# A change to a kernel

A Trainium2 kernel in Tile for eight cores. Each change is traced through the code before it is run; then its result is given, and at the end why.

## The inputs

The reference program's inputs, by name, type and shape, before any split over the cores:

~~~text
x: bfloat16 [2708, 512]
adj: bfloat16 [2708, 2708]
L1_gnn_Wks: bfloat16 [8, 512, 64]
L1_gnn_Wqs: bfloat16 [8, 512, 64]
L1_gnn_Wvs: bfloat16 [8, 512, 64]
L1_gnn_Wo: bfloat16 [8, 64, 512]
L2_gnn_W1: bfloat16 [512, 512]
L2_gnn_b1: bfloat16 [512]
L2_gnn_W3: bfloat16 [512, 512]
L2_gnn_b3: bfloat16 [512]
L2_gnn_Wf: bfloat16 [512, 512]
L2_gnn_bf: bfloat16 [512]
L3_gnn_W: bfloat16 [512, 512]
L3_gnn_b: bfloat16 [512]
~~~

## The kernel

This version passes the check below.

~~~python
from concourse import mybir
import concourse.bass as bass
from concourse.masks import make_identity
A = mybir.ActivationFunctionType
O = mybir.AluOpType
X = mybir.AxisListType
BF = mybir.dt.bfloat16
F32 = mybir.dt.float32
N = 2708
D = 512
T3 = 3
R = 339
NC = 8
P = 115
QO = (0, 112, 224)
QW = (112, 112, 115)
NB = 22
TB = ((0, 7), (7, 14), (14, 22))
CP = 352
NE = 5
W2 = NC * CP
RP = 340
GRP = [list(range(8))]
ET = mybir.EngineType
SUM_MIN, SUM_MAX = 1e-30, 1e30
SYNC = mybir.DependencyInfo(mybir.DependencyClass.Sync, mybir.DependencyReason.DATA)
def input_shard_spec():
    return {}
def kernel(tc, ins, outs):
    with tc.sbuf_pool(name="sb", bufs=1) as sb, tc.psum_pool(name="ps", bufs=2) as pp:
        with tc.manual_schedule(engines={ET.PE, ET.Activation, ET.DVE, ET.Pool}):
            good, redo = body(tc, ins, outs, sb, pp)
        with tc.If(good < 128):
            redo()
def body(tc, ins, outs, sb, pp):
    nc = tc.nc
    out = outs[0]
    x, adj = ins["x"], ins["adj"]
    pid_s = nc.sync.partition_id()
    start_s = nc.sync.snap((pid_s >> 1) * 677 + (pid_s % 2) * 338).with_bounds(min_val=0, max_val=N - R)
    pid_v = nc.vector.partition_id()
    xo = sb.tile([P, T3, D], BF, name="xo")
    adjn = sb.tile([P, T3, W2], BF, name="adjn", tag="big")
    def cols(t):
        return slice(QO[t], QO[t] + QW[t])
    def zero_pads(flat):
        v = flat.rearrange("p (k c) -> p k c", c=2 * CP)
        nc.gpsimd.memset(v[:, :, R : CP + 1], 0.0)
        nc.gpsimd.memset(v[:, :, CP + R : 2 * CP], 0.0)
    def load_adj(dst, t):
        rows = adj[bass.ds(start_s + QO[t], P), :].rearrange("p (k c) -> p k c", k=4)
        dst = dst.rearrange("p (k c) -> p k c", k=4)
        return [
            nc.sync.dma_start(out=dst[:, :, 0:R], in_=rows[:, :, 0:R]),
            nc.sync.dma_start(out=dst[:, :, CP + 1 : CP + R], in_=rows[:, :, R : 2 * R - 1]),
        ]
    for t in range(T3):
        xr = x[bass.ds(start_s + QO[t], QW[t]), :]
        nc.sync.dma_start(out=xo[: QW[t], t, :], in_=xr)
    for t in range(T3):
        zero_pads(adjn[:, t, :])
    for t in range(2):
        load_adj(adjn[:, t, :], t)
    ones = sb.tile([128, 512], BF, name="ones")
    nc.vector.memset(ones[:], 1.0)
    ident = sb.tile([128, 128], BF, name="ident")
    make_identity(nc, ident[:])
    mhalf = sb.tile([P, 8], F32, name="mhalf")
    nc.vector.memset(mhalf[:], -0.5)
    act0 = sb.tile([P, 8], F32, name="act0")
    HW = 4 * P
    emall = sb.tile([128, NE, 2 * HW + 16], BF, name="em")
    em = [emall[:, i, :] for i in range(NE)]
    vx = [sb.tile([128, 4, 132], BF, name=f"vx{q}") for q in range(T3)]
    kT = sb.tile([128, T3, 4, 128], BF, name="kT")
    rec = sb.tile([P, T3, NC], F32, name="rec")
    rdeg0 = sb.tile([P, T3], F32, name="rdeg0")
    nc.gpsimd.memset(rec[:], 1.0)
    nc.gpsimd.memset(rdeg0[:], 1.0)
    for v in vx:
        nc.gpsimd.memset(v[:], 1.0)
    nc.gpsimd.memset(kT[:, 2], 0.0)
    nc.scalar.activation(act0[:], mhalf[:], A.Exp)
    def s_tile():
        return pp.tile([128, 2, 512], F32, name="s_ps", tag="s")
    def m_tile(k, shape=None, dt=F32):
        if k == "c":
            return c_tile(shape, dt)
        return pp.tile(shape or [128, 512], dt, name=f"m{k}_ps", tag=f"m{k}", bufs=1)
    def c_tile(shape=None, dt=F32):
        return pp.tile(shape or [128, 512], dt, name="c_ps", tag="c")
    warm = m_tile(0)
    def keep_warm(n, first=False):
        for i in range(n):
            nc.tensor.matmul(warm[:, 8:512], ones[:, 0:128], ones[:, 0:504], start=first and i == 0, stop=True, skip_group_check=True)
    keep_warm(14, True)
    h = [sb.tile([128, D], BF, name=f"h{q}") for q in range(T3)]
    nc.gpsimd.memset(h[2][96:128, :], 0.0)
    mv = sb.tile([P, T3, 2], F32, name="mv")
    rstd = sb.tile([P, T3, 2], F32, name="rstd")
    def ln_stats(src, t, shift=True):
        w = QW[t]
        st = sb.tile([P, 6], F32, name="st", tag="st", bufs=3)
        nc.vector.bn_stats(st[:w], src[:w, t, :])
        nc.vector.bn_aggr(mv[:w, t, :], st[:w])
        nc.vector.tensor_scalar(mv[:w, t, 1:2], mv[:w, t, 1:2], 1e-5, None, O.add)
        nc.gpsimd.tensor_tensor(rstd[:w, t, 0:1], mv[:w, t, 1:2], mhalf[:w, 0:1], O.pow)
        if shift:
            nc.gpsimd.tensor_scalar(rstd[:w, t, 1:2], mv[:w, t, 0:1], rstd[:w, t, 0:1], -1.0, O.mult, O.mult)
    def ln_dve(src, t):
        w = QW[t]
        nc.vector.tensor_scalar(h[t][:w], src[:w, t, :], mv[:w, t, 0:1], rstd[:w, t, 0:1], O.subtract, O.mult)
    def ln_act(src, t):
        w = QW[t]
        return nc.scalar.activation(h[t][:w], src[:w, t, :], A.Relu, bias=rstd[:w, t, 1:2], scale=rstd[:w, t, 0:1])
    def send(cc, k, dst, src, repeat="R p f -> S p R f"):
        inc = cc.remote_dma_broadcast_einops(dst, src, remote_sem=cc.sems[k], repeat=repeat)
        cc.wait_inc(cc.sems[k], inc, acquire=[dst])
    ROWS = "R b i f -> S (R i) b f"
    def nrows(q):
        return 16 * (TB[q][1] - TB[q][0])
    def send_rows(cc, q, dst, halves=(2,)):
        b0, b1 = TB[q]
        cuts = (b0, b0 + 4, b1) if q in halves else (b0, b1)
        for i in range(len(cuts) - 1):
            rows = h[q][16 * (cuts[i] - b0) : 16 * (cuts[i + 1] - b0), :]
            send(cc, q + i, dst[:, cuts[i] : cuts[i + 1], :], rows.rearrange_multi_partition("(b i) f -> b i f", i=16), ROWS)
    g1 = sb.tile([128, NB, D], BF, name="g1")
    g2 = sb.tile([128, NC * T3 * 528], BF, name="g2")
    vall = g2[:, 0 : NB * 528].rearrange("p (b c) -> p b c", b=NB)
    g2y = vall[:, :, 0:D]
    g2o = g2[:].rearrange("p (r t f) -> p r t f", r=NC, t=T3)
    maskn = sb.tile([128, T3, W2], BF, name="maskn")
    incT = sb.tile([128, NB, RP], BF, name="incT")
    adjT = sb.tile([128, NB, RP], BF, name="adjT")
    cnt = sb.tile([P, T3], F32, name="cnt")
    sv = sb.tile([P, T3], F32, name="sv")
    dsv = sb.tile([P, T3, P], BF, name="dsv")
    def count(t):
        nc.vector.tensor_scalar(maskn[:P, t, :], adjp[:, t, :], 0.0, 0.0, O.is_gt, O.add, accum_out=cnt[:, t : t + 1])
        nc.gpsimd.tensor_scalar(sv[:, t : t + 1], cnt[:, t : t + 1], 1e-24, None, O.max)
        nc.gpsimd.tensor_tensor(sv[:, t : t + 1], sv[:, t : t + 1], mhalf[:, 0:1], O.pow)
    def diag_s(t):
        nc.vector.tensor_scalar(dsv[:, t, :], ident[:P, :P], sv[:, t : t + 1], None, O.mult)
    adjp = sb.tile([P, T3, W2], BF, name="adjp", tag="late")
    def perm(t):
        nc.vector.tensor_copy(adjp[:, t, :].rearrange("p (b r i) -> p b r i", b=NB, r=NC), adjn[:, t, :].rearrange("p (r b i) -> p b r i", b=NB, r=NC))
    def key_block(rows, b):
        return rows[:, 128 * b : 128 * b + 128]
    slots = {}
    def tr_evict(k, dstT, eng):
        q, g = k // 3, k % 3
        tl = slots[k]
        cp = nc.scalar.copy if eng == "A" else nc.vector.tensor_copy
        w = QW[q]
        if g < 2:
            d = dstT[:, 8 * g : 8 * g + 8, cols(q)].rearrange("p (a b) c -> p a b c", a=2)
            cp(d, tl[:, :, 0 : 4 * w].rearrange("p a (b c) -> p a b c", b=4))
        else:
            for a, n in ((0, 4), (1, 2)):
                b0 = 8 * g + 4 * a
                cp(dstT[:, b0 : b0 + n, cols(q)], tl[a][:, 0 : n * w].rearrange("p (b c) -> p b c", b=n))
    def tr_mm(k, with_mask):
        q, g = k // 3, k % 3
        tl = slots[k]
        w = QW[q]
        for i in range(8 if g < 2 else 6):
            bank = tl[:, i // 4, :] if g < 2 else tl[i // 4]
            o = bank[:, (i % 4) * w : (i % 4 + 1) * w]
            if with_mask:
                nc.tensor.matmul(o, key_block(maskn[:w, q, :], 8 * g + i), dsv[:w, q, :w], start=False, stop=True, skip_group_check=True)
            else:
                nc.tensor.matmul(o, key_block(adjp[:w, q, :], 8 * g + i), ident[:w, :w], start=(i % 4 == 0), stop=True, skip_group_check=True)
    def tr_adj(k, eng):
        slots[k] = s_tile() if k % 3 < 2 else [c_tile(), c_tile()]
        tr_mm(k, False)
        tr_evict(k, adjT, eng)
    def tr_inc(k, eng):
        tr_mm(k, True)
        tr_evict(k, incT, eng)
    x1 = sb.tile([P, T3, D], F32, name="x1")
    rs = sb.tile([P, T3], F32, name="rs")
    svb = sb.tile([P, T3], BF, name="svb")
    def row_sum(t):
        scratch = emall[:P].rearrange("p n c -> p (n c)")[:, 0:W2]
        nc.scalar.activation(scratch, adjp[:, t, :], A.Copy, accum_out=rs[:, t : t + 1])
    def row_degree(t):
        nc.gpsimd.tensor_scalar(svb[:, t : t + 1], sv[:, t : t + 1], 1.0, None, O.mult)
        nc.gpsimd.tensor_scalar(sv[:, t : t + 1], svb[:, t : t + 1], 1.0, None, O.mult)
        nc.gpsimd.tensor_scalar(rdeg0[:, t : t + 1], cnt[:, t : t + 1], sv[:, t : t + 1], rs[:, t : t + 1], O.mult, O.add)
    lasts = []
    with tc.collective(replica_groups=GRP, shared_outs=[g1[:]], sems=3) as cc:
        for t in range(T3):
            ln_stats(xo, t)
        for t in range(T3):
            lasts.append(ln_act(xo, t))
            send_rows(cc, t, g1, ())
        perm(0)
        count(0)
        tr_adj(0, "A")
        tr_adj(1, "A")
        keep_warm(4)
        perm(1)
        diag_s(0)
        tr_inc(0, "A")
        count(1)
        nc.gpsimd.memset(emall[:, :, 6 * P - 18 :], 0.0)
        tr_adj(2, "D")
        tr_inc(1, "A")
        row_sum(0)
        row_degree(0)
        tr_adj(3, "A")
        tr_inc(2, "D")
        diag_s(1)
    def wdma(out_, in_, after):
        d = nc.sync.dma_start(out=out_, in_=in_)
        tc.add_manual_dep(d.ins, after.ins.name, SYNC, reason="loads behind the gathers")
    def load_wh(name, ap):
        w = sb.tile([128, 4, NC, 64], BF, name=name)
        for c in range(4):
            wdma(w[:, c], ap.rearrange("h (p c) k -> c p h k", c=4)[c], last_h)
        return w
    last_h = lasts[-1]
    wk = load_wh("wk", ins["L1_gnn_Wks"])
    wv = sb.tile([128, NC, 4, 64], BF, name="wv")
    wdma(wv[:].rearrange("p h c k -> p h (c k)"), ins["L1_gnn_Wvs"].rearrange("h (p c) k -> p h (c k)", c=4), last_h)
    for d in load_adj(adjn[:, 2, :], 2):
        tc.add_manual_dep(d.ins, last_h.ins.name, SYNC, reason="loads behind the gathers")
    wq = load_wh("wq", ins["L1_gnn_Wqs"])
    def late_weights(after):
        bvec = sb.tile([128, 2, 4], BF, name="bvec")
        brow = sb.tile([1, 2, D], BF, name="brow")
        b13 = sb.tile([128, 2, 4], F32, name="b13")
        ws = []
        aps = (
            ("wo", ins["L1_gnn_Wo"].rearrange("h k f -> (h k) f")),
            ("w1", ins["L2_gnn_W1"]), ("w3", ins["L2_gnn_W3"]), ("wf", ins["L2_gnn_Wf"]), ("wl", ins["L3_gnn_W"]),
        )
        late = sb.tile([128, len(aps), 4, D], BF, name="late", tag="late")
        for i, (name, ap) in enumerate(aps):
            w = late[:, i]
            wdma(w, ap.rearrange("(c p) f -> p c f", p=128), after)
            ws.append(w)
            if i == 0:
                wdma(bvec[:, 0, :], ins["L2_gnn_b1"].rearrange("(c p) -> p c", p=128), after)
                wdma(bvec[:, 1, :], ins["L2_gnn_b3"].rearrange("(c p) -> p c", p=128), after)
                wdma(brow[:, 0, :], ins["L2_gnn_bf"].rearrange("(o f) -> o f", o=1), after)
                wdma(brow[:, 1, :], ins["L3_gnn_b"].rearrange("(o f) -> o f", o=1), after)
        return ws, bvec, brow, b13
    mrow = sb.tile([P, T3], F32, name="mrow")
    dm = sb.tile([P, T3, P], BF, name="dm")
    dz = sb.tile([128, RP], BF, name="dz")
    id16 = sb.tile([128, 16], BF, name="id16")
    mb = sb.tile([128, RP], BF, name="mb")
    zb = sb.tile([128, RP], BF, name="zb")
    f0_ = sb.tile([P, W2 // 2], BF, name="f0", tag="e0", bufs=1)
    f1 = sb.tile([P, T3, W2 // 4], BF, name="f1", tag="th", bufs=1)
    def tie_rows(t):
        hw = W2 // 4
        v = f1[:, t, :]
        f0 = maskn[:P, 2, 0 : W2 // 2] if t == 2 else f0_[:]
        nc.vector.tensor_tensor(f0[:], adjp[:, t, 0 : W2 // 2], adjp[:, t, W2 // 2 :], O.max)
        yield
        nc.vector.tensor_tensor(v, f0[:, 0:hw], f0[:, hw:], O.max)
        yield
        nc.vector.tensor_tensor(v[:, 0:352], v[:, 0:352], v[:, 352:704], O.max)
        nc.vector.tensor_tensor(v[:, 0:176], v[:, 0:176], v[:, 176:352], O.max)
        yield
        nc.vector.tensor_reduce(mrow[:, t : t + 1], v[:, 0:176], X.X, O.max)
        nc.vector.tensor_scalar(mrow[:, t : t + 1], mrow[:, t : t + 1], 1.0, None, O.max)
        nc.vector.tensor_scalar(dm[:, t, :], ident[:P, :P], mrow[:, t : t + 1], None, O.mult)
    def tie_id():
        nc.vector.tensor_copy(id16[:], ident[:, bass.ds(nc.vector.snap(pid_v * 16), 16)])
    def tie_bcast(ts, k):
        pm = m_tile(k)
        for t in ts:
            nc.tensor.matmul(pm[:, cols(t)], ones[: QW[t], 0:128], dm[: QW[t], t, : QW[t]], start=(t == ts[0]), stop=True, skip_group_check=True)
        c = slice(QO[ts[0]], QO[ts[-1]] + QW[ts[-1]])
        nc.vector.tensor_copy(mb[:, c], pm[:, c])
        nc.vector.tensor_scalar(zb[:, c], mb[:, c], 1.0, None, O.is_equal)
        c = slice(c.start, c.stop - c.stop % 16)
        v = [z[:, c].rearrange("p (b i) -> p b i", i=16) for z in (dz, zb)]
        nc.vector.tensor_tensor(v[0], v[1], id16[:].unsqueeze(1).to_broadcast([128, (c.stop - c.start) // 16, 16]), O.mult)
        if ts[-1] == 2:
            nc.vector.tensor_tensor(dz[:, 336:R], zb[:, 336:R], id16[:, 0:3], O.mult)
    flatm = maskn[:].rearrange("p t f -> p (t f)")
    tT = [flatm[:, NB * QO[q] : NB * (QO[q] + QW[q])].rearrange("p (b c) -> p b c", b=NB) for q in range(T3)]
    def tie_mask(q, t):
        w, (b0, b1) = QW[q], TB[t]
        nc.vector.tensor_tensor(
            tT[q][:, b0:b1], adjT[:, b0:b1, cols(q)], mb[:, cols(q)].unsqueeze(1).to_broadcast([128, b1 - b0, w]), O.is_equal
        )
        if t == q:
            base = NB * QO[q] + b0 * w
            blk = flatm[:, base : base + 7 * (w + 16)].rearrange("p (b c) -> p b c", b=7)[:, :, 0:16]
            nc.vector.tensor_tensor(blk, blk, dz[:, QO[q] : QO[q] + 112].rearrange("p (b i) -> p b i", i=16), O.max)
            if q == 2:
                blk = tT[q][:, NB - 1, 112:115]
                nc.vector.tensor_tensor(blk, blk, dz[:, 336:R], O.max)
    qT = sb.tile([128, T3, 4, P], BF, name="qT")
    kall = sb.tile([128, T3, 4, NC * 128], BF, name="kall", tag="big")
    def rows_T(src, w, k, relu=False):
        pt = m_tile(k, [128, 4, 256], BF)
        hT = sb.tile([128, 4, P], BF, name="hT", tag="hT", bufs=2)
        for c in range(4):
            part = src[:, c::4] if relu else src[:, c * 128 : (c + 1) * 128]
            nc.tensor.matmul(pt[:, c, 0:w], part, ident[:w, :w], is_transpose=True, start=True, stop=True)
        if relu:
            nc.vector.tensor_scalar(hT[:, :, 0:w], pt[:, :, 0:w], 0.0, None, O.max)
        else:
            nc.vector.tensor_copy(hT[:, :, 0:w], pt[:, :, 0:w])
        return hT[:, :, 0:w]
    def l0_part(ps, q, a, b):
        for i in range(a, b):
            nc.tensor.matmul(ps[: QW[q], :], incT[:, i, cols(q)], g1[:, i, :], start=(i == 0), stop=(i == NB - 1))
    x1_keep = nc.dram_tensor("x1_keep", [P, T3, D], F32).ap()
    def l0_fin(ps, q):
        w = QW[q]
        nc.vector.reciprocal(rdeg0[:w, q : q + 1], rdeg0[:w, q : q + 1])
        nc.vector.scalar_tensor_tensor(x1[:w, q, :], ps[:w, :], rdeg0[:w, q : q + 1], xo[:w, q, :], O.mult, O.add)
        nc.sync.dma_start(out=x1_keep[:w, q, :], in_=x1[:w, q, :])
        ln_stats(x1, q, False)
    def proj_T(w, hT, k, done, cuts=(1,)):
        pk = m_tile(k)
        n = hT.shape[2]
        for j in range(4):
            for c in range(4):
                nc.tensor.matmul(
                    pk[:, j * n : (j + 1) * n], w[:, c, 2 * j : 2 * j + 2, :].rearrange("p h k -> p (h k)"), hT[:, c, :],
                    start=(c == 0 and j == 0), stop=(c == 3), skip_group_check=True,
                )
            if j in cuts:
                yield
        done(pk[:, 0 : 4 * n].rearrange("p (j q) -> p j q", j=4))
        yield
    def project(cc, q, ks, with_z=True, q_first=False):
        w = QW[q]
        hT = rows_T(h[q][:w], w, ks[0], True)
        yield
        def k_done(pk):
            n = nrows(q)
            kv = kT[:, q, :, 0:n].rearrange("p j (i b) -> p j b i", i=16)
            nc.vector.tensor_copy(kv[:, :, 0:7], pk[:, :, 0:112].rearrange("p j (b i) -> p j b i", b=7))
            if w > 112:
                nc.vector.tensor_copy(kv[:, :, 7, 0 : w - 112], pk[:, :, 112:w])
            send(cc, 2 * q, kall[:, q, :, 0 : NC * n].rearrange("p j (r c) -> p j r c", r=NC), kT[:, q, :, 0:n], "R p j f -> S p j R f")
        def q_done(pq):
            if not with_z:
                nc.vector.tensor_copy(qT[:, q, :, 0:w], pq)
                return
            nc.vector.tensor_tensor(qT[:, q, :, 0:w], pq, zb[:, cols(q)].unsqueeze(1).to_broadcast([128, 4, w]), O.mult)
        queries = proj_T(wq, hT, ks[3], q_done, (0, 1, 2) if q else (1,))
        yield from proj_T(wk, hT, ks[1], k_done)
        if q_first:
            yield from queries
        pv = m_tile(ks[2])
        for c in range(4):
            nc.tensor.matmul(pv[:w, :], hT[:, c, :], wv[:, :, c, :], start=(c == 0), stop=(c == 3))
            if c == 1:
                yield
        (nc.vector.tensor_copy if q else nc.scalar.copy)(
            vx[q][:w, :, 0:130].rearrange("p j (h k) -> p j h k", h=2)[:, :, :, 0:64],
            pv[:w, :].rearrange("p (j h k) -> p j h k", j=4, h=2),
        )
        send(cc, 2 * q + 1, vall[:, TB[q][0] : TB[q][1], :], vx[q][: nrows(q)].rearrange("p j c -> p (j c)").rearrange_multi_partition("(b i) f -> b i f", i=16), ROWS)
        yield
        if not q_first:
            yield from queries
    def run(g, n):
        for _ in range(n):
            next(g)
    SEGS = ((0, (0,)), (1, (0, 1, 2)), (0, (1, 2)), (2, (0, 1, 2)))
    units = [(q, t, j, hf, g) for g, (q, ts) in enumerate(SEGS) for t in ts for j in range(4) for hf in range(2)]
    sps, accs = {}, {}
    def unit(u):
        q, t, j, hf, _ = units[u]
        b0, b1 = TB[t]
        return q, t, j, range(b0 + 4 * hf, min(b0 + 4 * hf + 4, b1)), QW[q]
    def qk(u):
        if u >= len(units):
            return
        q, t, j, blocks, w = unit(u)
        sp = sps[u] = s_tile()
        for i, b in enumerate(blocks):
            b0, b1 = TB[t]
            nb = b1 - b0
            for hh in range(2):
                nc.tensor.matmul(
                    sp[:, hh, i * w : (i + 1) * w],
                    kall[hh * 64 : hh * 64 + 64, t, j, b - b0 : b - b0 + 127 * nb + 1 : nb], qT[hh * 64 : hh * 64 + 64, q, j, 0:w],
                    start=(i == 0), stop=True, skip_group_check=True,
                )
    def soft(u):
        q, t, j, blocks, w = unit(u)
        n = len(blocks) * w
        e = sb.tile([128, 2 * HW], BF, name="e", tag="e", bufs=4)
        ev = e[:, 0 : 2 * n].rearrange("p (a b) -> p a b", a=2)
        m = em[u % NE]
        a = nc.scalar.activation(ev, sps.pop(u)[:, :, 0:n], A.Exp, scale=0.125)
        mask = tT[q][:, blocks[0] : blocks[-1] + 1, :].rearrange("p r c -> p (r c)").unsqueeze(1).to_broadcast([128, 2, n])
        nc.vector.tensor_tensor(m[:, 0 : 2 * n].rearrange("p (a b) -> p a b", a=2), ev, mask, O.mult)
        return a
    def av(u):
        q, t, j, blocks, w = unit(u)
        g = units[u][4]
        if g not in accs:
            accs[g] = [c_tile(), c_tile()]
        first, last = TB[SEGS[g][1][0]][0], TB[SEGS[g][1][-1]][1] - 1
        for hh in range(2):
            a = accs[g][(2 * j + hh) // 4]
            col = ((2 * j + hh) % 4) * 65
            for i, b in enumerate(blocks):
                c0 = (hh * len(blocks) + i) * w
                nc.tensor.matmul(
                    a[:, col : col + 65], em[u % NE][:, c0 : c0 + 128], vall[:, b, j * 132 + hh * 65 : j * 132 + hh * 65 + 65],
                    start=(col == 0 and b == first), stop=(b == last), skip_group_check=True,
                )
    spill = sb.tile([P, NC, 65], F32, name="spill", tag="e0", bufs=1)
    def put_aside(g):
        w = QW[SEGS[g][0]]
        for i in range(2):
            nc.vector.tensor_copy(spill[:w, 4 * i : 4 * i + 4].rearrange("p h k -> p (h k)"), accs[g][i][:w, 0:260])
    def attn_out(cc, q, acc, on_act, aside=False):
        w = QW[q]
        oq = sb.tile([P, NC, 64], BF, name="oq", tag="oq", bufs=1)
        vs = [acc[i][:w, 0:260].rearrange("p (h k) -> p h k", h=4) for i in range(2)]
        if aside:
            for i in range(2):
                sp = spill[:w, 4 * i : 4 * i + 4]
                nc.vector.tensor_tensor(sp, sp, vs[i], O.add)
                vs[i] = sp
            yield
        for i, v in enumerate(vs):
            r = rec[:w, q, 4 * i : 4 * i + 4]
            nc.vector.reciprocal(r, v[:, :, 64])
            nc.vector.tensor_tensor(oq[:w, 4 * i : 4 * i + 4], v[:, :, 0:64], r.unsqueeze(2).to_broadcast([w, 4, 64]), O.mult)
            if aside:
                yield
        spread = 0 if on_act else 1
        yield
        for _ in range(spread):
            yield
        oT = rows_T(oq[:w].rearrange("p h k -> p (h k)"), w, 0)
        yield
        for _ in range(spread):
            yield
        po = m_tile(1)
        for j in range(4):
            nc.tensor.matmul(po[:w, :], oT[:, j, :], wo[:, j, :], start=(j == 0), stop=(j == 3))
            if j == 1 and spread:
                yield
        for _ in range(spread):
            yield
        nc.vector.tensor_tensor(x1[:w, q, :], po[:w, :], x1[:w, q, :], O.add)
        for _ in range(2 * spread):
            yield
        ln_stats(x1, q)
        for _ in range(2 * spread):
            yield
        if on_act:
            ln_act(x1, q)
        else:
            hp = sb.tile([P, D], BF, name="hp", tag="oq", bufs=1)
            nc.gpsimd.tensor_scalar(hp[:w], x1[:w, q, :], rstd[:w, q, 0:1], rstd[:w, q, 1:2], O.mult, O.add)
            nc.gpsimd.tensor_scalar(h[q][:w], hp[:w], 0.0, None, O.max)
        if cc is not None:
            send_rows(cc, q, g1)
    def step(u):
        a = soft(u)
        qk(u + 2)
        if u > 1:
            av(u - 2)
        return a
    ORDER = [(0, 0), (1, 0), (2, 0), (0, 1), (0, 2), (1, 1), (1, 2), (2, 1), (2, 2)]
    HEAD = 4
    class Agg:
        def __init__(self, gsrc, aT, live, order=ORDER, head=HEAD):
            self.gsrc, self.aT, self.live = gsrc, aT, live
            two, one = s_tile(), s_tile()
            self.acc = [b[:, 0 : 4 * w].rearrange("p (f c) -> p f c", f=4) for b, w in zip((two[:, 0, :], one[:, 0, :], two[:, 1, :]), QW)]
            self.tail = order[head:]
            self.blocks(order[:head], None)
        def rest(self, chain, pre=()):
            self.live = list(pre)
            self.blocks(self.tail, chain)
            return self.live
        def blocks(self, order, chain):
            for q, t in order:
                for half in range(2):
                    b0, b1 = TB[t]
                    for b in range(b0, b0 + 4) if half == 0 else range(b0 + 4, b1):
                        for f in range(4):
                            nc.tensor.matmul(
                                self.acc[q][:, f, :], self.gsrc[:, b, f * 128 : (f + 1) * 128], self.aT[:, b, cols(q)],
                                start=(f == 0 and b == 0), stop=(b == NB - 1), skip_group_check=True,
                            )
                    for g in self.live:
                        next(g, None)
                if t == 2:
                    self.live.append(chain(q, self.acc[q]))
                    next(self.live[-1])
            if chain is None:
                drain(self.live)
    def drain(live):
        for _ in range(12):
            for g in live:
                next(g, None)
    acc0 = m_tile(1)
    tr_adj(4, "A")
    l0_part(acc0, 0, 0, 7)
    drain([tie_rows(0)])
    tie_id()
    tr_adj(5, "D")
    l0_part(acc0, 0, 7, 14)
    drain([tie_rows(1)])
    l0_part(acc0, 0, 14, 22)
    tr_inc(3, "A")
    tr_inc(4, "A")
    tr_inc(5, "A")
    row_sum(1)
    l0_fin(acc0, 0)
    acc1 = m_tile(0)
    l0_part(acc1, 1, 0, 11)
    ln_dve(x1, 0)
    row_degree(1)
    masks = {4: (1, 0), 13: (1, 1), 19: (1, 2), 29: (0, 1), 31: (0, 2), 42: (2, 0), 45: (2, 1), 55: (2, 2)}
    with tc.collective(replica_groups=GRP, shared_outs=[kall[:], g2[:]], sems=6) as cc:
        pr0 = project(cc, 0, (1, 1, 1, 1))
        run(pr0, 1)
        perm(2)
        l0_part(acc1, 1, 11, 13)
        run(pr0, 2)
        tr_adj(6, "A")
        count(2)
        l0_part(acc1, 1, 13, 14)
        run(pr0, 2)
        tr_adj(7, "A")
        row_sum(2)
        tie_bcast((0, 1), "c")
        l0_part(acc1, 1, 14, 17)
        run(pr0, 2)
        diag_s(2)
        tie_mask(0, 0)
        tr_adj(8, "D")
        l0_part(acc1, 1, 17, 20)
        tr_inc(6, "A")
        tr_inc(7, "A")
        l0_part(acc1, 1, 20, 22)
        qk(0)
        qk(1)
        l0_fin(acc1, 1)
        tr_mm(8, True)
        acc2 = m_tile(1)
        l0_part(acc2, 2, 0, 3)
        pr1 = project(cc, 1, (0, 0, 0, 0), q_first=True)
        pr2 = project(cc, 2, (0, 1, 0, 1))
        ties = tie_rows(2)
        done = 3
        for u in range(17):
            step(u)
            if u == 0:
                ln_dve(x1, 1)
            if u == 1:
                tr_evict(8, incT, "A")
            if u in masks:
                tie_mask(*masks[u])
            if u in (1, 2, 3, 4):
                run(pr1, (1, 2, 4, 2)[u - 1])
            n = {0: 3, 2: 2, 3: 2, 4: 4, 5: 4, 6: 4}.get(u, 0)
            l0_part(acc2, 2, done, done + n)
            done += n
            if u == 2:
                row_degree(2)
            if u == 7:
                l0_fin(acc2, 2)
            if u == 9:
                put_aside(0)
            if u == 10:
                ln_dve(x1, 2)
            if u >= 12:
                run(pr2, 1)
    with tc.collective(replica_groups=GRP, shared_outs=[g1[:]], sems=4) as cc:
        hooks = []
        for u in range(17, len(units)):
            a = step(u)
            if u in (20, 21, 22, 23):
                next(ties, None)
            if u == 26:
                tie_bcast((2,), 0)
            if u == 24:
                (wo, w1, w3, wf, wl), bvec, brow, b13 = late_weights(a)
            if u in (27, 28, 29, 30):
                run(pr2, 1)
            if u == 33:
                hooks.append(attn_out(cc, 1, accs[1], False))
            if u == 49:
                hooks.append(attn_out(cc, 0, accs[2], False, True))
            for g in hooks:
                next(g, None)
            if u in masks:
                tie_mask(*masks[u])
            if u == 40:
                nc.vector.tensor_copy(b13[:], bvec[:])
        av(len(units) - 2)
        av(len(units) - 1)
        last = attn_out(cc, 2, accs[3], True)
        next(last)
        ag = Agg(g1, adjT, [last])
    def ev4(tgt, bias=None):
        g = sb.tile([128, 4, P], BF, name="gT", tag="gT", bufs=2)
        g = g[:, :, 0 : tgt.shape[2]]
        if bias is None:
            nc.vector.tensor_copy(g[:, 0:2, :], tgt[:, 0:2, :])
            nc.scalar.copy(g[:, 2:4, :], tgt[:, 2:4, :])
            return g
        for f in range(4):
            if f % 2:
                nc.scalar.activation(g[:, f, :], tgt[:, f, :], A.Relu, bias=b13[:, bias, f : f + 1])
            else:
                nc.vector.tensor_scalar(g[:, f, :], tgt[:, f, :], b13[:, bias, f : f + 1], 0.0, O.add, O.max)
        return g
    def rows_mm(g, w, k, extra=()):
        py = m_tile(k)
        n, m = w.shape[2], g.shape[2]
        for c in range(4):
            nc.tensor.matmul(py[:m, 0:n], g[:, c, :], w[:, c, :], start=(c == 0), stop=(c == 3 and not extra))
        for i, (l, r) in enumerate(extra):
            nc.tensor.matmul(py[:m, 0:n], l[:, :m], r, start=False, stop=(i == len(extra) - 1))
        return py[:m, 0:n]
    ccol = sb.tile([128, NB + 1], F32, name="ccol")
    call = sb.tile([128, NC, NB + 1], F32, name="call")
    safe = sb.tile([P, 2, T3 * NC], F32, name="safe")
    safeb = sb.tile([128, 1], BF, name="safeb")
    nsafe = sb.tile([1, 1], mybir.dt.int32, name="nsafe")
    csum = sb.tile([128, NB], F32, name="csum")
    sel = sb.tile([128, 8, 16], F32, name="sel")
    blk8 = sb.tile([128, 8], F32, name="blk8")
    cown = sb.tile([P, NB], F32, name="cown")
    rdeg = sb.tile([P, T3], F32, name="rdeg")
    flg = sb.tile([128, 2], F32, name="flg")
    dup = sb.tile([128, 1], F32, name="dup")
    bb = sb.tile([P, D], BF, name="bb")
    cdr = sb.tile([P, T3], F32, name="cdr")
    nc.gpsimd.memset(flg[:, 0:1], 0.0)
    nc.gpsimd.memset(flg[:, 1:2], -1.0)
    nc.gpsimd.memset(rdeg[:], 1.0)
    nc.gpsimd.memset(ccol[:, NB : NB + 1], 1.0)
    def mask_step(i):
        for m in range(3 * i, min(3 * i + 3, NB)):
            nc.vector.tensor_scalar(incT[:, m, 0:R], adjT[:, m, 0:R], 0.0, 0.0, O.not_equal, O.add, accum_out=ccol[:, m : m + 1])
    rsum = flatm[:, 0 : 11 * R]
    def degrees():
        for i in range(8):
            mask_step(i)
            yield
        nc.vector.tensor_copy(dup[:], flg[:, bass.ds(nc.vector.snap(pid_v % 2), 1)])
        nc.vector.scalar_tensor_tensor(ccol[:, 0:NB], incT[:, :, 0], dup[:], ccol[:, 0:NB], O.mult, O.add)
        flat = rec[:].rearrange("p q h -> p (q h)")
        nc.vector.tensor_scalar(safe[:, 0, :], flat, SUM_MIN, None, O.is_ge)
        nc.vector.tensor_scalar(safe[:, 1, :], flat, SUM_MAX, None, O.is_le)
        nc.vector.tensor_reduce(ccol[:P, NB : NB + 1], safe[:].rearrange("p a b -> p (a b)"), X.X, O.min)
        t1 = rsum[:].rearrange("p (m c) -> p m c", m=11)
        for i, (a, b) in enumerate(((0, 3), (3, 6), (6, 9), (9, 11))):
            nc.vector.tensor_tensor(t1[:, a:b], incT[:, a:b, 0:R], incT[:, 11 + a : 11 + b, 0:R], O.add)
            if i % 2:
                yield
        nc.vector.tensor_tensor(t1[:, 0:5], t1[:, 0:5], t1[:, 5:10], O.add)
        nc.vector.tensor_tensor(t1[:, 0], t1[:, 0], t1[:, 10], O.add)
        yield
        nc.vector.tensor_tensor(t1[:, 0:2], t1[:, 0:2], t1[:, 2:4], O.add)
        nc.vector.tensor_tensor(t1[:, 0], t1[:, 0], t1[:, 1], O.add)
        nc.vector.tensor_tensor(t1[:, 0], t1[:, 0], t1[:, 4], O.add)
        yield
        nc.vector.tensor_copy(sel[:], id16[:].unsqueeze(1).to_broadcast([128, 8, 16]))
        nc.vector.tensor_reduce(blk8[:], ident[:].rearrange("p (b i) -> p b i", i=16), X.X, O.add)
        yield
    def phase1(ag, pre=()):
        with tc.collective(replica_groups=GRP, shared_outs=[g2[:]], sems=4) as cc:
            def conv1(q, tgt):
                g = ev4(tgt)
                w = QW[q]
                yield
                ph = c_tile()
                for f in range(4):
                    for c in range(4):
                        nc.tensor.matmul(ph[:, f * w : (f + 1) * w], w1[:, c, f * 128 : (f + 1) * 128], g[:, c, :], start=(c == 0 and f == 0), stop=(c == 3), skip_group_check=True)
                hr = ev4(ph[:, 0 : 4 * w].rearrange("p (f c) -> p f c", f=4), 0)
                yield
                py = rows_mm(hr, w3, q % 2)
                nc.scalar.copy(h[q][:w], py)
                send_rows(cc, q, g2y)
            return Agg(g2y, adjT, ag.rest(conv1, pre))
    def scales():
        own = sb.tile([P, 1], F32, name="own")
        pr = c_tile()
        nc.tensor.matmul(pr[:P, :], ones[0:1, :P], brow[:, 1, :], start=True, stop=True)
        nc.vector.tensor_copy(bb[:], pr[:P, :])
        yield
        pr = c_tile()
        for q in range(T3):
            nc.tensor.matmul(pr[:P, q : q + 1], rsum[:, QO[q] : QO[q] + P], ones[:, 0:1], start=(q == 0), stop=True, skip_group_check=True)
        yield
        nc.vector.tensor_reduce(csum[:], call[:, :, 0:NB].rearrange("p r m -> p m r"), X.X, O.add)
        nc.vector.tensor_reduce(safeb[:], call[:, :, NB], X.X, O.min)
        yield
        pc = m_tile(0)
        nc.tensor.matmul(pc[:P, 0:NB], sel[:].rearrange("p b i -> p (b i)")[:, :P], csum[:], start=True, stop=True)
        yield
        nc.vector.memset(own[:], 0.0)
        nc.vector.tensor_scalar(own[0:1, :], dup[0:1, :], -1.0, None, O.mult)
        for q in range(T3):
            b0, b1 = TB[q]
            nc.vector.tensor_tensor(cown[:, b0:b1], pc[:P, b0:b1], blk8[:P, 0 : b1 - b0], O.mult)
        for q in range(T3):
            w = QW[q]
            nc.vector.tensor_reduce(rdeg[:w, q : q + 1], cown[:w, TB[q][0] : TB[q][1]], X.X, O.add)
        yield
        nc.vector.tensor_tensor(rdeg[:, 0:1], rdeg[:, 0:1], own[:], O.add)
        nc.vector.reciprocal(rdeg[:], rdeg[:])
        nc.vector.tensor_tensor(cdr[:], pr[:P, 0:T3], rdeg[:], O.mult)
        yield
        pn = m_tile(0)
        nc.tensor.matmul(pn[0:1, 0:1], safeb[:], ones[:, 0:1], start=True, stop=True)
        yield
        nc.vector.tensor_copy(nsafe[:], pn[0:1, 0:1])
    ag = phase1(ag, [degrees()])
    def phase2(ag, first):
        outs_ = [g1[:], call[:]] if first else [g1[:]]
        with tc.collective(replica_groups=GRP, shared_outs=outs_, sems=5 if first else 4) as cc:
            def conv2(q, tgt):
                g = ev4(tgt, 1)
                yield
                py = rows_mm(g, wf, q % 2, [(ones[0:1, :], brow[:, 0, :])])
                w = QW[q]
                th = sb.tile([P, D], F32, name="th", tag="th", bufs=1)
                nc.scalar.activation(th[:w], py, A.Tanh)
                nc.vector.tensor_tensor(x1[:w, q, :], x1[:w, q, :], th[:w], O.add)
                ln_stats(x1, q)
                yield
                yield
                yield
                yield
                ln_act(x1, q)
                send_rows(cc, q, g1)
            if first:
                send(cc, 4, call[:], ccol[:])
            return Agg(g1, incT, ag.rest(conv2) + ([scales()] if first else []), ORDER, 4)
    ag = phase2(ag, True)
    ov = out[:, :].rearrange("(k c) f -> c k f", k=4)
    def add_bias():
        for q in range(T3):
            w = QW[q]
            nc.vector.scalar_tensor_tensor(x1[:w, q, :], bb[:w], cdr[:w, q : q + 1], x1[:w, q, :], O.mult, O.add)
            yield
    def phase3(ag, pre):
        with tc.collective(replica_groups=GRP, shared_outs=[g2[:]], sems=6) as cc:
            def final(q, tgt):
                g = ev4(tgt)
                yield
                w = QW[q]
                for hf in range(2):
                    c = slice(hf * 256, hf * 256 + 256)
                    k = 2 * q + hf
                    py = rows_mm(g, wl[:, :, c], k % 2)
                    nc.vector.scalar_tensor_tensor(h[q][:w, c], py, rdeg[:w, q : q + 1], x1[:w, q, c], O.mult, O.add)
                    send(cc, k, g2o[:w, :, q, c], h[q][:w, c])
                    r0 = QO[q]
                    nc.sync.dma_start(out=ov[r0 : r0 + w, :, c], in_=g2o[:w, 0:8:2, q, c])
                    lo = 1 if q == 0 else 0
                    (nc.scalar if q == 2 else nc.sync).dma_start(out=ov[338 + r0 + lo : 338 + r0 + w, :, c], in_=g2o[lo:w, 1:8:2, q, c])
            drain(ag.rest(final, [pre]))
    phase3(ag, add_bias())
    good = nc.values_load(nsafe[0:1, 0:1], min_val=0, max_val=128)
    def redo():
        for q in range(T3):
            nc.sync.dma_start(out=x1[: QW[q], q, :], in_=x1_keep[: QW[q], q, :])
        with tc.collective(replica_groups=GRP, shared_outs=[kall[:], g2[:]], sems=6) as cc:
            for q in range(T3):
                ln_stats(x1, q)
                ln_act(x1, q)
                for _ in project(cc, q, (0, 1, 0, 1), with_z=False):
                    pass
        adq, ex = maskn[:P, 0, :], maskn[:P, 1, :]
        scr = g1[:P].rearrange("p b f -> p (b f)").bitcast(F32)
        bias, sc = scr[:, 0:W2], scr[:, W2 : 2 * W2]
        mx = sb.tile([P, 2], F32, name="mx")
        for q in range(T3):
            w = QW[q]
            exT = maskn[:, 2, 0 : NB * w].rearrange("p (b c) -> p b c", b=NB)
            zero_pads(adq)
            load_adj(adq, q)
            blk = adq[:w, bass.ds(nc.vector.snap(pid_v * CP + QO[q]), w)]
            nc.vector.tensor_tensor(blk, blk, ident[:w, :w], O.max)
            nc.vector.tensor_scalar(bias, adq, -1.0, 1e16, O.add, O.mult)
            accs[q] = [c_tile(), c_tile()]
            for hd in range(NC):
                j, hh = hd // 2, hd % 2
                for t in range(T3):
                    sp = s_tile()
                    n = nrows(t)
                    for a in range(2):
                        nc.tensor.matmul(
                            sp[:w, a, 0 : 4 * n], qT[hh * 64 : hh * 64 + 64, q, j, 0:w],
                            kall[hh * 64 : hh * 64 + 64, t, j, 4 * a * n : 4 * (a + 1) * n], start=True, stop=True,
                        )
                    for a in range(2):
                        for r in range(4):
                            c0 = (4 * a + r) * CP + QO[t]
                            v = [z[:w, c0 : c0 + n].rearrange("p (b i) -> p b i", i=16) for z in (sc, bias)]
                            s = sp[:w, a, r * n : (r + 1) * n].rearrange("p (i b) -> p b i", i=16)
                            nc.vector.scalar_tensor_tensor(v[0], s, 0.125, v[1], O.mult, O.add)
                nc.vector.tensor_reduce(mx[:w, 0:1], sc[:w], X.X, O.max)
                nc.vector.tensor_scalar(mx[:w, 1:2], mx[:w, 0:1], -1.0, None, O.mult)
                nc.scalar.activation(
                    ex[:w].rearrange("p (b r i) -> p r b i", b=NB, r=NC), sc[:w].rearrange("p (r b i) -> p r b i", b=NB, r=NC), A.Exp, bias=mx[:w, 1:2]
                )
                for g in range(3):
                    pt = m_tile(g % 2, [128, 8, 128], BF)
                    nb = min(8, NB - 8 * g)
                    for i in range(nb):
                        nc.tensor.matmul(pt[:, i, 0:w], key_block(ex[:w], 8 * g + i), ident[:w, :w], is_transpose=True, start=True, stop=True)
                    nc.vector.tensor_copy(exT[:, 8 * g : 8 * g + nb, :], pt[:, 0:nb, 0:w])
                col = (hd % 4) * 65
                for b in range(NB):
                    nc.tensor.matmul(
                        accs[q][hd // 4][:w, col : col + 65], exT[:, b, :], vall[:, b, j * 132 + hh * 65 : j * 132 + hh * 65 + 65],
                        start=(hd % 4 == 0 and b == 0), stop=(b == NB - 1), skip_group_check=True,
                    )
            for _ in attn_out(None, q, accs[q], True):
                pass
        with tc.collective(replica_groups=GRP, shared_outs=[g1[:]], sems=3) as cc:
            for q in range(T3):
                send_rows(cc, q, g1, ())
        ag = phase1(Agg(g1, adjT, []))
        ag = phase2(ag, False)
        phase3(ag, add_bias())
    return good, redo
~~~

## The check

Each version is built for the chip and then run in the instruction-level simulator with its race detector on. The run must end, and the outputs must be finite and agree with the reference within bounds. A version can fail by a data race, a semaphore race, a deadlock, NaN or inf, wrong values, a read of memory that it has not written, or a refusal by the build. The simulator fills memory that was never written with NaN and refuses most reads of bytes that still belong to an earlier tile. Tile gives a tile its slot at its first write; tiles of one tag take their slots in the order in which the code first writes them, while other ready work may be reordered; a deadlock over slots is found when the kernel is built.

## Change 1, to the kernel above

~~~diff
--- before.py
+++ after.py
@@ -471,8 +471,8 @@
         if u > 1:
             av(u - 2)
         return a
-    ORDER = [(0, 0), (1, 0), (2, 0), (0, 1), (0, 2), (1, 1), (1, 2), (2, 1), (2, 2)]
-    HEAD = 4
+    ORDER = [(q, t) for t in range(T3) for q in range(T3)]
+    HEAD = 6
     class Agg:
         def __init__(self, gsrc, aT, live, order=ORDER, head=HEAD):
             self.gsrc, self.aT, self.live = gsrc, aT, live
@@ -744,7 +744,7 @@
                 send_rows(cc, q, g1)
             if first:
                 send(cc, 4, call[:], ccol[:])
-            return Agg(g1, incT, ag.rest(conv2) + ([scales()] if first else []), ORDER, 4)
+            return Agg(g1, incT, ag.rest(conv2) + ([scales()] if first else []))
     ag = phase2(ag, True)
     ov = out[:, :].rearrange("(k c) f -> c k f", k=4)
     def add_bias():
~~~

### Trace

1. The diff, hunk by hunk.
 - `ORDER` becomes (0,0),(1,0),(2,0),(0,1),(1,1),(2,1),(0,2),(1,2),(2,2). It indexes the accumulators in `self.acc`, the `TB` blocks of `gsrc`, and `aT`.
 - `HEAD` goes from 4 to 6. Six pairs are coded in `Agg.__init__` and three in `rest`. This moves every `next(g, None)` tied to the halves.
 - `phase2` drops `ORDER, 4`, so its inner `Agg` also takes the new defaults. No shape, tag or semaphore count changes.

2. Accumulation flags: can the new order break a group? `start=(f == 0 and b == 0)` fires once per q, at t=0, and (q,0) is still first for each q. The accumulators are `two[:, 0, :]`, `one[:, 0, :]` and `two[:, 1, :]`, which are three separate banks. The Trainium skill (PSUM page) says a `first_mm` clears the written bits of its own bank only. `stop` is at b=21, in (q,2), after (q,0) and (q,1). `chain(q, ...)` starts at t==2, when q is complete. This closes.

3. The first Agg, `Agg(g1, adjT, [last])`, has a head that now also reads t=1 for q=1 and q=2. Were those rows sent in time? The hook for q=1 starts at u=33 and the one for q=0 at u=49. The latter has about 13 yields and ends near u=62, before u=71. `last` has two remaining advances, and both fall in (0,0), so the q=2 rows are sent there. Rows t=2 are read only in `rest`. This closes.

4. `degrees` has 13 yields. The old tail gave it 10 advances; the new one gives 6. Could `ccol` be sent unfinished? The next head has 12 half steps, and `drain(self.live)` adds 12 more before the phase1 `Agg` returns. `send(cc, 4, call[:], ccol[:])` is coded after that. The masked `incT` is also complete before `Agg(g1, incT, ...)` reads it. This closes.

5. conv1 in phase1 needs three advances, the third ending in `send_rows(cc, q, g2y)`.
 - After (0,2): q=0 has advance 1. (1,2): q=0 gets 2 and 3, so it is sent; q=1 gets 1.
 - (2,2): q=1 gets 2 and 3, so it is sent; q=2 gets 1.
 - Next head, (0,0): q=2 gets 2 and 3 and is sent before any t=2 read.
 Both t=0 and t=1 were sent before the head reads them. This closes.

6. conv2 in phase2 is longer. Advance 1 is `ev4`; advance 2 runs through `ln_stats`; three more empty advances follow; only advance 6 runs `ln_act(x1, q)` and `send_rows(cc, q, g1)`. Is q=0 sent before the head reads `g1`?
 - Old tail (0,2),(1,1),(1,2),(2,1),(2,2): q=0 gets advance 1, then 2–3, then 4–5, then 6 in the first half of (2,1). It is sent inside `rest`.
 - New tail (0,2),(1,2),(2,2): advance 1, then 2–3, then 4–5. `rest` returns with q=0 not sent.

7. The next line coded is the head of `Agg(g1, incT, ...)`, pair (0,0), half 0. In `blocks` the matmuls come first: `self.gsrc[:, b, f * 128 : (f + 1) * 128]` for b=0..3, 16 matmuls. Only then does `for g in self.live: next(g, None)` give q=0 its sixth advance and call `send`, whose `cc.wait_inc(cc.sems[k], inc, acquire=[dst])` covers `g1[:, 0:7, :]`. So the first four blocks are read before the acquire that should precede them.
 Later reads: q=0 is sent before half 1. q=1, at advance 3 after the tail, reaches 6 in (1,0) half 0, ahead of (0,1). q=2, at 1, reaches 6 in (2,0) half 0, ahead of `rest`. Only b=0..3 of q=0 is early.

8. What do those reads see? `g1` already holds the gather consumed by phase1, so the bytes are written and finite; neither unwritten memory nor NaN arises. Is the read ordered with the peers' writes? `g1` is in the phase2 collective's `shared_outs`, so peers may write it once that collective is ready. The only receiving-side wait for this piece is the acquire coded afterwards. A peer's send needs its own `ln_act`, not this core's 16 matmuls. Local tracking can hold back this core's own broadcast, but no printed line holds back seven peers. The read and a remote write of `g1[:, 0:4, :]` are unordered. How `tc.collective` places its ready signal is not printed; were it after these matmuls, the values would still be stale.

9. Remaining places: `s` slots. A new Agg takes both; q=2's `ev4` is coded before it in `rest`, so the old banks have their last reads already coded. `scales` starts after `send` of `call` and only gains advances. phase3's tail has three pairs and then 12 drains, enough for `final` and `add_bias`: `add_bias` advances on q=0 after (0,2) half 0, ahead of `final(0)`'s second advance in (1,2). q=1 and q=2 follow in the same way. These close.

10. Finding: on every core the phase2 head reads four blocks of `g1` before their acquire, unordered with the peers' remote writes. The race comes first, on every schedule; stale layer data, hence wrong values, would follow from the same misplacement. The forecast is a data race, with wrong values as the alternative.

Verdict before the run: it fails with a data race (chance of passing: 4 in 100).

### Result

The version failed with a data race.

~~~text
concourse.bass_interp.WorkerRaceCondition: Worker process crashed during simulation: 1 (exit code 1), 3 (exit code 1), 4 (exit code 1), 5 (exit code 1), 6 (exit code 1), 7 (exit code 1), 8 (exit code 1)
Worker 1 raised bass_rust.RaceCondition: Multi-core race on g1_166: prior op issued by core 0, current op issued by core 1 (detected on core 0)
WRITE(g1_166) without proper synchronization with prior op READ(g1_166) which is core 0 PE instruction #4035, but this WRITE is only synchronized with core 0 PE instructions through #3542.
Prior Instruction I-9307 :  PE Ldweights wait:S[DMAHOSTGEN1_88]>=96 in=[dt.bfloat16@g1_166_set:[[11264, 128], [1, 128]]] tile_size=(128, 128) tile_position=(0, 0)  layer=timed_kernel
Current Instruction I-2956 :  PL RemoteDMABroadcastHostgenTriggerAnt wait:S[Activation_88]>=118 out=[dt.bfloat16@g1_166_set:[[11264, 128], [1, 3584]]] in=[dt.bfloat16@h0_160_set:[[512, 112], [1, 512]]] contiguous_bytes=1024 remote_sem=102 remote_sem_name=collective_1_88 local_sem_update=SyncUpdate(sync_type='semaphore', id=124, ant_name='DMAHOSTGEN3_88', update_mode='sem-add-imm', update_value=16, update_reg=None) src_stride_d=0 src_stride_i=4194304 src_stride_j=262144 dst_stride_s=4194304 dst_stride_i=1024 dst_stride_j=262144 dim_i=7 dim_j=16 dst_shared=False cce=0 cce_dtype=0 replica_group_s [cut]
Prior Instruction Traceback:
File "kernel.py", line 32, in kernel
good, redo = body(tc, ins, outs, sb, pp)
File "kernel.py", line 748, in body
ag = phase2(ag, True)
File "kernel.py", line 747, in phase2
return Agg(g1, incT, ag.rest(conv2) + ([scales()] if first else []))
File "kernel.py", line 482, in __init__
self.blocks(order[:head], None)
File "kernel.py", line 493, in blocks
nc.tensor.matmul(
~~~

## Trying a fix

Step 7 found this fault. PE instruction #4035, the `Ldweights` on core 0, is its early head read; the h0 broadcast I-2956 from core 1, 3584 columns or 7 blocks wide, is the peer write. The send must move from `conv2`'s sixth advance to its fifth, inside `rest`.

~~~diff
--- before.py
+++ after.py
@@ -740,5 +740,4 @@
                 yield
                 yield
-                yield
                 ln_act(x1, q)
                 send_rows(cc, q, g1)
~~~

With three empty yields, q=0 sends in the second half of (2,2), so its acquire precedes the whole head. q=1 sends in (0,0) half 1 and q=2 in (1,0) half 1, both ahead of their reads. The call from `redo` gets the same cure. The new risk is an earlier PE wait, but the peers' sends need only matmuls coded before the head, so no cycle appears. A fault hidden behind the first race remains possible. Chance of passing: 90 in 100.

The patched version passed the check.

The run confirms that the fifth advance cures the race under the check, with `ORDER`, `HEAD` and phase2's defaults kept; the patched version was not run on a chip. It gives up one empty step before `ln_act` for every q. "must move" is too strong: one more advance before the head would also do. "need only matmuls coded before the head" holds for q=0; q=2's `rows_mm` is coded inside it.

## Why change 1 failed

Of this core's reads and writes of the buffer, an acquire holds only those that are coded after it; this is settled for `cc.wait_inc`. Before the change, the tail (0,2),(1,1),(1,2),(2,1),(2,2) protected these reads, with q=0's send and acquire in (2,1) half 0.

On a chip this harms too: the core's own broadcast into `g1` is coded after its reads, so its own rows in b=0..3 are the previous layer's, and peers' rows are old or new by timing.

The trace in hindsight. Steps 6 and 7 decided it, and both hold. Recounted: `degrees` has 13 yields, `attn_out` for q=0 also 13 with its end at u=62, and in the failing version q=1 and q=2 of conv2 reach six at (1,0) and (2,0) half 0. Step 8 left the place of the collective's ready signal open; the message settles that the write is not ordered after the read. The stale values named as the alternative need reads coded before the acquire; in the patched version q=0 is acquired in (2,2) half 1, inside `rest`. The margin is nil: that is the tail's last half step.

To carry over. When a loop order drives generators that issue sends, recount each generator's advances against its yields, and check that each send and acquire is coded before the first read of the rows that it covers, especially where the head of the next layer begins.
